# A change to a kernel

A Trainium2 kernel in raw Bass. Each change is traced through the code before it is run; then its result is given, and at the end why.

## The inputs

From the reference program:

~~~python
kernel_name = 'mk_early_fusion_d2_tok_img1024_r4_dbd7f9'
~~~

The reference program's inputs, by name, type and shape:

~~~text
x: float32 [16, 96, 96, 3]
txt: float32 [16, 77, 256]
L0_tok_W_proj: float32 [256, 768]
L0_tok_b_proj: float32 [256]
L0_tok_pos_emb: float32 [36, 256]
L0_attn_qkv_w: float32 [256, 768]
L0_attn_qkv_b: float32 [768]
L0_attn_out_w: float32 [256, 256]
L0_attn_out_b: float32 [256]
L0_ffn_up: float32 [8, 512, 256]
L0_ffn_gate: float32 [8, 512, 256]
L0_ffn_down: float32 [8, 256, 512]
L0_ffn_router: float32 [8, 256]
L0_ffn_w_up_s: float32 [512, 256]
L0_ffn_w_gate_s: float32 [512, 256]
L0_ffn_w_down_s: float32 [256, 512]
L1_attn_in_proj_w: float32 [512, 256]
L1_attn_in_proj_b: float32 [512]
L1_attn_conv_w: float32 [256, 1, 4]
L1_attn_conv_b: float32 [256]
L1_attn_x_proj_w: float32 [96, 256]
L1_attn_x_proj_b: float32 [96]
L1_attn_dt_proj_w: float32 [256, 64]
L1_attn_dt_proj_b: float32 [256]
L1_attn_A_log: float32 [1, 16]
L1_attn_D_param: float32 [256]
L1_attn_out_proj_w: float32 [256, 256]
L1_attn_out_proj_b: float32 [256]
L1_attn_skip_proj_w: float32 [256, 256]
L1_attn_skip_proj_b: float32 [256]
L1_ffn_clip_x: float32 [1]
L1_ffn_clip_down: float32 [1]
L1_ffn_w_gate: float32 [704, 256]
L1_ffn_w_up: float32 [704, 256]
L1_ffn_w_down: float32 [256, 704]
~~~

## The kernel

This version passes the check below. Parts that the changes do not touch are left out, as marked.

~~~python
from contextlib import ExitStack
import numpy as np
import concourse.bass as bass
from concourse import mybir
F32 = mybir.dt.float32
BF16 = mybir.dt.bfloat16
I32 = mybir.dt.int32
ALU = mybir.AluOpType
ACT = mybir.ActivationFunctionType
AX = mybir.AxisListType
P = 128
B, IMG, TXT, D = 16, 36, 77, 256
S = IMG + TXT
SROWS = S // 16 * 16
ATTN_LOADS = 9
T = B * S
KT = D // P
PATCH = 768
PK = PATCH // P
HEADS, HD = 16, 16
QUADS = HEADS // 4
HT8 = P // HD
EXPERTS, HID = 8, 512
HT = HID // P
EPS = 1e-5
LN_OPS, LN_VAR = 11, 7
CHOICE_OPS = 6
WORK = 9472
NEG = -1e30
UP, GATE, DOWN, EW = 0, KT * HID, 2 * KT * HID, 2 * KT * HID + HT * D
STATES, TAPS, RANK = 16, 4, 64
GB = 2
GROUPS = B // GB
N = GB * S
CHUNKS = STATES // 2
FFN, FT, FP = 704, 6, 128
FLAST = FFN - (FT - 1) * FP
QMAX = 127.0
ROUND = 1.5 * 2.0 ** 23
S4 = S + S % 2
AT_CONV, AT_SILU, AT_RANK, AT_RANK_OUT, AT_DT, AT_SOFTPLUS, AT_STEPS = 0, 1, 2, 3, 4, 4, 5
AT_GATE, AT_OUT, AT_RESID = 1, 1, 2
AT_NORMALISE, AT_TURN, AT_IN, AT_PAD = 4, 5, 6, 7
OPENING = 1
AT_SKIP = (3, 4)
FIRST_SEQS, OTHER_SEQS = slice(0, GB), slice(GB, B)
BUT_ONE_SEQS, ONE_SEQ = slice(0, B - 1), slice(B - 1, B)
ROUTER_BANKS = (0, 1, 3, 4)
TAIL_SEQS = 4
# ... lines 50 to 55 stand in the diff
C_ID, C_MQ, C_UP = 0, 128, 128 + S
C_REP = C_UP + S
C_E8 = C_REP + 32
C_K128 = C_E8 + EXPERTS
NK128 = (T + ETILE - 1) // ETILE
C_TILE = C_K128 + NK128
C_RES = C_TILE + ETILES
C_RES8 = C_RES + EXPERTS * B
C_TOKEN = C_RES8 + EXPERTS
C_NOBODY = C_TOKEN + B
NCONST = C_NOBODY + 1
class Seq:
    def __init__(self, eng, sem, base=0):
        self.eng, self.sem, self.base, self.n = eng, sem, base, 0
    def done(self, instruction):
        instruction.then_inc(self.sem, 1)
        self.n += 1
    def wait(self):
        self.eng.wait_ge(self.sem, self.base + self.n)
    def step(self, instruction):
        self.done(instruction)
        self.wait()
def build(nc, a, out):
    ctx = ExitStack()
    with ctx:
        def sb(name, shape, dt=F32):
            return ctx.enter_context(nc.sbuf_tensor(name, shape, dt))
        def sem(name):
            return ctx.enter_context(nc.semaphore(name))
        ps = ctx.enter_context(nc.psum_tensor("ps", [P, 8, 512], F32))
# ... lines 86 to 92 stand in the diff
        round_at = sb("round_at", [P, 2])
        stats = sb("stats", [S, B, 6])
        lnt = sb("lnt", [S, 6, B])
        mean = sb("mean", [S, B])
        rstd = sb("rstd", [S, B])
        shift = sb("shift", [S, B])
        arena = sb("arena", [P, EXPERTS * EW])
        work = sb("work", [P, WORK])
        ident = const[:, C_ID:C_ID + P]
        def psb(bank):
            return ps[:, bank, :].bitcast(BF16)
        def decay_ps(n):
            return ps[:, 4 + n, 0:KT * N].rearrange("p (q s) -> p q s", s=S)
        def view(store, at, shape, parts=P):
            n = int(np.prod(shape))
            v = store[0:parts, at:at + n]
            if len(shape) > 1:
                names = "abcd"[:len(shape)]
                v = v.rearrange(f"p ({' '.join(names)}) -> p {' '.join(names)}", **{k: s for k, s in zip(names[1:], shape[1:])})
            return v
        class Place:
            def __init__(self, store, at=0):
                self.store, self.at = store, at
            def take(self, shape, parts=P):
                v = view(self.store, self.at, shape, parts)
                self.at += int(np.prod(shape))
                assert self.at <= self.store.shape[1], self.at
                return v
        pl = Place(arena)
        patches = pl.take((PK, B * IMG))
        tok_w = pl.take((PK, D))
        tok_bias = pl.take((KT,))
        pos = pl.take((KT, IMG))
        tokT = pl.take((KT, B * IMG))
        pl = Place(work)
        qk_w = pl.take((KT, 2 * KT, P))
        qk_b = pl.take((2 * KT,))
        v_w = pl.take((KT, D))
        v_b = pl.take((D,), S)
        o_w = pl.take((KT, D))
        o_b = pl.take((D,), S)
        head_mask = pl.take((2,))
        xn = pl.take((D,), S)
        xT = pl.take((KT, S))
        qkT = pl.take((2 * KT, S))
        negmax = pl.take((HEADS,), S)
        vh = [pl.take((HEADS, 32), S) for _ in range(2)]
        probs = pl.take((QUADS, 4, S), S)
        probsT = pl.take((QUADS, 4, S), S)
        attn = pl.take((QUADS, S))
        rsum = pl.take((HEADS, 1), S)
        attn_n = pl.take((D,), S)
        attn_nT = pl.take((KT, S))
        assert pl.at <= WORK - D - 1
        zero = view(work, WORK - D - 1, (D + 1,))
        sh_w = sb("sh_w", [P, EW])
        xn2_all = sb("xn2", [P, B, D + 1])
        xn2_named = xn2_all[0:S]
        xn2 = xn2_named[:, :, 0:D]
# ... lines 152 to 157 stand in the diff
        rtop = pl.take((B, 1), S)
        rpick = pl.take((B, EXPERTS), S)
        chosen = pl.take((B, EXPERTS), S)
        prefix = pl.take((B, EXPERTS), S)
        total = pl.take((EXPERTS, B), S)
        summed = pl.take((EXPERTS, B), S)
        etiles = pl.take((EXPERTS, NK128), S)
        ecount = pl.take((EXPERTS,), S)
        esum = pl.take((EXPERTS,), S)
        ebase = pl.take((EXPERTS,), S)
        tile_ge = pl.take((ETILES, EXPERTS), S)
        tile_e = pl.take((ETILES,), S)
        slotf = pl.take((B,), S)
        s_gate = pl.take((2, 4 * S))
        raw_d = view(work, pl.at, (KT, FFN))
        s_hT = pl.take((HT, 4 * S))
        chosenb = sb("chosenb", [S, B, EXPERTS], BF16)
        upperb = sb("upperb", [S, S], BF16)
        onesb = sb("onesb", [S, S], BF16)
        slot = sb("slot", [S, B], I32)
        tile_expert = sb("tile_expert", [1, ETILES], I32)
        xg_named = [pl.take((D + 1,)) for _ in range(2)]
        xg = [t[:, 0:D] for t in xg_named]
        xgT = [pl.take((KT, ETILE)) for _ in range(2)]
        e_gate = [pl.take((HID,)) for _ in range(2)]
        e_h = [pl.take((HID,)) for _ in range(2)]
        e_hT = pl.take((HT, ETILE))
        e_y = [pl.take((D,)) for _ in range(2)]
        w_int = [pl.take((D // 2,), FP).bitcast(BF16) for _ in range(2)]
        slot_token = sb("slot_token", [P, ETILES], I32)
        apart = sb("apart", [P, ETILES])
        slots_in = nc.dram_tensor("slots_in", (SLOTS, D + 1), F32).ap()
        answers_e = nc.dram_tensor("answers_e", (T + SLOTS, D), F32).ap()
        pl = Place(sh_w)
        in_w = pl.take((KT, 2 * D))
        in_b = pl.take((2 * KT,))
        conv_w = pl.take((KT, TAPS))
        conv_b = pl.take((KT,))
        rank_w = pl.take((KT, RANK))
        rank_b = pl.take((1,), RANK)
        bc_w = pl.take((KT, 96))
# ... lines 199 to 207 left out
        pl = Place(xT2_flat)
# ... lines 209 to 232 left out
        guq = sb("guq", [P, KT, 2 * FT * FP], BF16)
        gq, uq = guq[:, :, 0:FT * FP], guq[:, :, FT * FP:2 * FT * FP]
        dq = sb("dq", [FP, FT, D], BF16)
        wscale = sb("wscale", [P, 3, FT])
        winv = sb("winv", [P, 2 * FT])
        clips = sb("clips", [P, 2])
        clip_sig = sb("clip_sig", [P, 2])
        raw_gu = xn2_all[0:FP, :, 0:D]
        pl = Place(arena)
        hid = pl.take((FT, T), FP)
# ... lines 243 to 257 left out
        xqT = pl.take((KT * T // 2,)).bitcast(BF16).rearrange("p (k t) -> p k t", k=KT)
        pl4 = Place(work)
        hq = pl4.take((FT * T // 2,), FP).bitcast(BF16).rearrange("p (m t) -> p m t", m=FT)
        const_in, tok_in, txt_in, attn_in = sem("const_in"), sem("tok_in"), sem("txt_in"), sem("attn_in")
        cast_done, pool_set = sem("cast_done"), sem("pool_set")
# ... lines 263 to 266 left out
        score_ps, negmax_ready = sem("score_ps"), sem("negmax_ready")
# ... lines 268 to 285 left out
        xn3_ready, x3T_ps, x3T_ready, xin_ps, res_ps = sem("xn3_ready"), sem("x3T_ps"), sem("x3T_ready"), sem("xin_ps"), sem("res_ps")
        xpad_ready, res_ready, conv_ps, xc_ready = sem("xpad_ready"), sem("res_ready"), sem("conv_ps"), sem("xc_ready")
        proj_ps, proj_ready, dt_ps, softplus_ready = sem("proj_ps"), sem("proj_ready"), sem("dt_ps"), sem("softplus_ready")
        sp_step, bc_step, bc3_ready, delta_ready, dx_ready = (sem("sp_step"), sem("bc_step"), sem("bc3_ready"), sem("delta_ready"),
                                                              sem("dx_ready"))
        b_ps, decay_ready, c_out, c_in = sem("b_ps"), sem("decay_ready"), sem("c_out"), [sem("c_in0"), sem("c_in1")]
        drive_ready, state_ready, read_ready, read_used = sem("drive_ready"), sem("state_ready"), sem("read_ready"), sem("read_used")
        yT_ready, ssm_ps, resid3_ready = sem("yT_ready"), sem("ssm_ps"), sem("resid3_ready")
        pair_ready, decay_zero, shift_ready = sem("pair_ready"), sem("decay_zero"), sem("shift_ready")
        patch_in = [sem(f"patch_in{n}") for n in range(PK // 2)]
        clip_in, ffn_d_in = sem("clip_in"), sem("ffn_d_in")
        ffn_in, wq_step, wq_ready, wqT_ps, wqT_ready = sem("ffn_in"), sem("wq_step"), sem("wq_ready"), sem("wqT_ps"), sem("wqT_ready")
        f_step, xn4_ready, amax_ready, amaxT_ps, scale_ready, scale_ps = (sem("f_step"), sem("xn4_ready"), sem("amax_ready"),
                                                                      sem("amaxT_ps"), sem("scale_ready"), sem("scale_ps"))
        dscale_ready, dscaleT_ps, clip_exp = sem("dscale_ready"), sem("dscaleT_ps"), sem("clip_exp")
        xq_ready, xqT_ps, xqT_ready = sem("xq_ready"), sem("xqT_ps"), sem("xqT_ready")
        fgate_ps, fup_ps, fgate_ready = sem("fgate_ps"), sem("fup_ps"), sem("fgate_ready")
        hid_even, hid_odd, fup_ready = sem("hid_even"), sem("hid_odd"), sem("fup_ready")
        hmax_ready, hq_even, hq_odd, fdown_ps, fy_ready, final_ready = (sem("hmax_ready"), sem("hq_even"), sem("hq_odd"),
                                                                     sem("fdown_ps"), sem("fy_ready"), sem("final_ready"))
        fscale_ready = sem("fscale_ready")
        xmax_ready, xround, xclip, hround, hclip = sem("xmax_ready"), sem("xround"), sem("xclip"), sem("hround"), sem("hclip")
        gathered, resid2_ready = [sem(f"gathered{n}") for n in range(B // 4)], sem("resid2_ready")
        block = ctx.enter_context(nc.Block())
        @block.sync
        def _(sp):
            for part in range(PK // 2):
                k = slice(2 * part, 2 * part + 2)
                sp.dma_start(tok_w[:, k, :], a["tok_w"][:, k, :]).then_inc(patch_in[part], 16)
                sp.dma_start(patches[:, k, :], a["patches"][:, k, :]).then_inc(patch_in[part], 16)
            sp.dma_start(tok_bias, a["tok_b"]).then_inc(tok_in, 16)
            sp.dma_start(pos, a["pos"]).then_inc(tok_in, 16)
            sp.dma_start(const[:, :], a["const"]).then_inc(const_in, 16)
            sp.dma_start(resid[IMG:S, :, :], a["txt"].rearrange("b s d -> s b d")).then_inc(txt_in, 16)
            for dst, name in ((qk_w, "qk_w"), (qk_b, "qk_b"), (v_w, "v_w"), (o_w, "o_w"), (head_mask, "head_mask")):
                sp.dma_start(dst, a[name]).then_inc(attn_in, 16)
            for dst, name in ((v_b, "v_b"), (o_b, "o_b")):
                sp.dma_start(dst[0:SROWS], a[name].broadcast_to([SROWS, D])).then_inc(attn_in, 16)
                sp.dma_start(dst[SROWS:S], a[name]).then_inc(attn_in, 16)
            for c, name in enumerate(("clip_x", "clip_h")):
                sp.dma_start(clips[:, c:c + 1], a[name].broadcast_to([P, 1])).then_inc(clip_in, 16)
# ... lines 327 to 333 stand in the diff
            for e in range(EXPERTS):
                sp.dma_start(arena[:, e * EW:(e + 1) * EW], a["ex_w"][e]).then_inc(experts_in, 16)
            sp.wait_ge(scattered, 16 * B)
            def load_tile(j, par, first):
                if not first:
                    sp.wait_ge(xgT_ps, j - 1)
                    sp.wait_ge(token_kept, 3 * j - 3)
                sp.dma_start(xg_named[par], slots_in[bass.ds(j * ETILE, ETILE), :]).then_inc(xg_in[par], 16)
            load_tile(0, 0, True)
            load_tile(1, 1, True)
            for n, name in enumerate(("f_gate", "f_up")):
                sp.dma_start(raw_gu[:, n * FT:(n + 1) * FT, :], a[name]).then_inc(ffn_in, 16)
            sp.wait_ge(sdown_ps, 8)
            for dst, name in ((in_w, "in_w"), (in_b, "in_b"), (conv_w, "conv_w"), (conv_b, "conv_b"), (rank_w, "rank_w"),
                              (rank_b, "rank_b"), (bc_w, "bc_w"), (bc_b, "bc_b"), (dt_w, "dt_w"), (dt_b, "dt_b"),
                              (d_par, "d_par"), (out_w, "out_w"), (skip_w, "skip_w"), (outskip_b, "outskip_b")):
                sp.dma_start(dst, a[name]).then_inc(ssm_in, 16)
            sp.dma_start(raw_d, a["f_down"]).then_inc(ffn_d_in, 16)
            sp.dma_start(a_neg, a["a_log"].broadcast_to([P, STATES])).then_inc(ssm_in, 16)
            with sp.Fori(0, (ETILES - 2) // 2) as i:
                j = 2 * i
                for par in range(2):
                    load_tile(j + par + 2, par, False)
            sp.wait_ge(wq_ready, 2 * FT)
            for par in range(2):
                sp.wait_ge(ey_out[par], 16 * (ETILES // 2))
            for n in range(B // 4):
                theirs = answers_e[4 * n * S:4 * (n + 1) * S].rearrange("(b s) d -> s b d", s=S)
                for rows in (slice(0, SROWS), slice(SROWS, S)):
                    sp.dma_start(xn2[rows, 4 * n:4 * n + 4, :], theirs[rows]).then_inc(gathered[n], 16)
            for g in range(GROUPS):
                par = g % 2
                sp.wait_ge(proj_ready, 4 * g + 2)
                sp.dma_start(c_rows[par], bc[STATES:2 * STATES, :]).then_inc(c_out, 16)
                sp.wait_ge(c_out, 16 * (g + 1))
                if g >= 2:
                    sp.wait_ge(read_ready, CHUNKS * (g - 1) + 2)
                sp.dma_start(c_all[par], c_rows[par].unsqueeze(0).broadcast_to([P, STATES, N])).then_inc(c_in[par], 16)
            for n in range(B // 2):
                sp.wait_ge(final_ready, 2 * n + 2)
                for rows in (slice(0, SROWS), slice(SROWS, S)):
                    sp.dma_start(out[2 * n:2 * n + 2, rows].rearrange("b s d -> s b d"), resid[rows, 2 * n:2 * n + 2, :]).then_inc(out_done, 16)
            sp.wait_ge(out_done, 16 * B)
        def pool_attention(pool):
            def spread_keys(b):
                pool.wait_ge(qk_ready, b + 1)
                pool.tensor_tensor(kz, qkT[:, KT:2 * KT, :].unsqueeze(2).broadcast_to([P, KT, 2, S]),
                                   head_mask.unsqueeze(1).unsqueeze(3).broadcast_to([P, KT, 2, S]), ALU.mult).then_inc(kz_ready, 1)
# ... lines 382 to 401 left out
        def pool_ssm(pool):
            def split(g, par):
                pool.wait_ge(proj_ready, 4 * g + 4)
                mid, low = slice(32, 64), slice(64, 96)
# ... lines 406 to 410 left out
            def step(g, par, c_loads, more=True):
                for c in range(CHUNKS):
# ... lines 413 to 422 left out
                    pool.tensor_tensor(read[kp], state[kp], c_all[par][:, 2 * c:2 * c + 2, :].unsqueeze(2).broadcast_to([P, 2, KT, N]), ALU.mult)\
# ... lines 424 to 435 left out
        @block.gpsimd
        def _(pool):
# ... lines 438 to 450 left out
            def keep_tokens(j):
                pool.wait_ge(xg_in[j % 2], 16 * (j // 2) + 16)
                named = xg_named[j % 2][:, D:D + 1]
                pool.tensor_scalar(apart[:, j:j + 1], named, float(T), float(P * j), ALU.is_ge, ALU.mult).then_inc(token_kept, 1)
# ... lines 455 to 470 left out
        def act_rstd(act, turn, seqs=slice(0, B), load=True):
# ... lines 472 to 477 left out
        def act_attention(act):
# ... lines 479 to 481 left out
            def exps(b, r):
                act.wait_ge(negmax_ready, QUADS * b + r + 1)
# ... lines 484 to 487 left out
            def turn_probs(b, r):
                act.wait_ge(probsT_ps, QUADS * b + r + 1)
                act.activation(probsT[:, r], ps[0:S, 3 + r, 0:4 * S].rearrange("p (j s) -> p j s", j=4), ACT.Copy).then_inc(turned_act, 1)
            def outputs(b):
                act.wait_ge(av_ps, b + 1)
                act.activation(attn, ps[:, 7, 0:QUADS * S].rearrange("p (r s) -> p r s", r=QUADS), ACT.Copy).then_inc(attn_copied, 1)
# ... lines 494 to 496 left out
            def step(b, back=True, more=True):
# ... lines 498 to 502 left out
                for r in range(1, QUADS):
# ... lines 504 to 571 left out
        def act_weights_down(act):
            for n in range(FT // 2):
                act.wait_ge(wqT_ps, 2 * FT + n + 1)
                for m in range(2 * n, 2 * n + 2):
                    rows = slice(0, FP if m < FT - 1 else FLAST)
                    last = act.activation(dq[rows, m, :], ps[rows, 1 + n, m % 2 * D:(m % 2 + 1) * D], ACT.Copy)
                last.then_inc(wqT_ready, 1)
        def act_ffn(act):
# ... lines 580 to 611 left out
            for piece in range(B // 2):
                if piece + 1 < B // 2:
                    round_hid(piece + 1)
                if piece % 2 == 1:
                    act.wait_ge(hclip, piece + 1)
                    cols = slice(2 * piece * S, (2 * piece + 2) * S)
                    act.activation(hq[:, :, cols], hid[:, :, cols], ACT.Identity, bias=round_at[0:FP, 1:2]).then_inc(hq_odd, 1)
        def act_ssm(act):
# ... lines 620 to 648 left out
            def projections(g, par, first=False):
# ... lines 650 to 653 left out
                for dst, rows in ((bc, 96), (bc_hi, 96), (bc3[par], 32)):
                    act.activation(dst[0:rows, :], ps[0:rows, 0, N:2 * N], ACT.Identity, bias=bc_b[0:rows, :]).then_inc(proj_ready, 1)
# ... lines 656 to 710 left out
            with act.Fori(0, (GROUPS - 4) // 2) as i:
                for half in range(2):
                    step(2 * i + 1 + half, 1 - half)
            step(GROUPS - 3, 1)
            step(GROUPS - 2, 0, turn_next=False)
            step(GROUPS - 1, 1, more=False, turn_next=False)
        @block.scalar
        def _(act):
            act_tokens(act)
            act_rstd(act, 0)
            act.wait_ge(clip_in, 2 * 16)
            act.activation(clip_sig[:, :], clips[:, :], ACT.Exp, scale=-1.0).then_inc(clip_exp, 1)
            act_attention(act)
            act_router(act)
            act_shared(act)
            act_experts(act)
            act_weights_down(act)
            act_rstd(act, 3, FIRST_SEQS)
            act_ssm(act)
            act_rstd(act, 6, LAST_SEQS, load=False)
            act_ffn(act)
        def dve_layernorm(dve, turn, seqs=slice(0, B)):
            q = Seq(dve, dve_ln, LN_OPS * turn)
            me, qe, mo, qo = (stats[:, seqs, k] for k in (1, 2, 4, 5))
            q.done(dve.tensor_tensor(lnt[:, 0, seqs], me, mo, ALU.add))
            q.done(dve.tensor_tensor(lnt[:, 1, seqs], me, mo, ALU.subtract))
            q.done(dve.tensor_tensor(lnt[:, 2, seqs], qe, qo, ALU.add))
            q.wait()
            q.done(dve.tensor_scalar(mean[:, seqs], lnt[:, 0, seqs], 0.5, None, ALU.mult))
            q.done(dve.tensor_scalar(lnt[:, 2, seqs], lnt[:, 2, seqs], 1.0 / D, EPS, ALU.mult, ALU.add))
            q.step(dve.tensor_tensor(lnt[:, 1, seqs], lnt[:, 1, seqs], lnt[:, 1, seqs], ALU.mult))
            q.step(dve.scalar_tensor_tensor(out=lnt[:, 2, seqs], in0=lnt[:, 1, seqs], scalar=0.25, in1=lnt[:, 2, seqs], op0=ALU.mult, op1=ALU.add))
            assert q.n == LN_VAR
            dve.wait_ge(act_ln, 2 * turn + 2)
            y, v, t = lnt[:, 3, seqs], lnt[:, 2, seqs], lnt[:, 4, seqs]
            q.step(dve.tensor_tensor(t, y, y, ALU.mult))
            q.step(dve.tensor_tensor(t, t, v, ALU.mult))
            q.step(dve.tensor_scalar(t, t, -0.5, 1.5, ALU.mult, ALU.add))
            q.step(dve.tensor_tensor(rstd[:, seqs], y, t, ALU.mult))
            assert q.n == LN_OPS
# ... lines 751 to 757 stand in the diff
            for m in range(KT):
# ... lines 759 to 765 stand in the diff
                    h = B // 2 * IMG
                    dve.tensor_tensor(tokT[:, m, c * h:(c + 1) * h].rearrange("p (b n) -> p b n", n=IMG),
                                      ps[:, 2 * m + c, 0:h].rearrange("p (b n) -> p b n", n=IMG),
                                      pos[:, m, :].unsqueeze(1).broadcast_to([P, B // 2, IMG]), ALU.add).then_inc(tokT_ready, 1)
            dve.wait_ge(txt_in, 16)
            for b in range(B):
                dve.wait_ge(img_ready, b // 2 + 1)
                dve.bn_stats(stats[:, b, :], resid[:, b, :]).then_inc(stats_done, 1)
            dve.wait_ge(stats_done, B)
        def dve_attention(dve):
            def normalise(b, first=False):
                if not first:
                    dve.wait_ge(xnT_ps, b)
                dve.tensor_scalar(xn, resid[:, b, :], mean[:, bass.ds(b, 1)], rstd[:, bass.ds(b, 1)], ALU.subtract, ALU.mult).then_inc(xn_ready, 1)
            def queries_keys(b):
                dve.wait_ge(qk_ps, b + 1)
                dve.tensor_tensor(qkT, ps[:, 1, 0:2 * KT * S].rearrange("p (t s) -> p t s", t=2 * KT),
                                  qk_b.unsqueeze(2).broadcast_to([P, 2 * KT, S]), ALU.add).then_inc(qk_ready, 1)
            def values(b, par):
                dve.wait_ge(v_ps, b + 1)
                dve.tensor_tensor(vh[par][:, :, 0:HD], ps[0:S, 0, 0:D].rearrange("p (h e) -> p h e", h=HEADS),
                                  v_b.rearrange("p (h e) -> p h e", h=HEADS), ALU.add).then_inc(v_ready, 1)
            def maxima(b):
                for r in range(QUADS):
                    dve.wait_ge(score_ps, QUADS * b + r + 1)
                    dve.tensor_reduce(negmax[:, 4 * r:4 * r + 4].unsqueeze(2), ps[0:S, 3 + r, 0:4 * S].rearrange("p (j s) -> p j s", j=4),
                                      AX.X, ALU.max, negate=True).then_inc(negmax_ready, 1)
            def turn_probs(b, r):
                dve.wait_ge(probsT_ps, QUADS * b + r + 1)
                dve.tensor_copy(probsT[:, r], ps[0:S, 3 + r, 0:4 * S].rearrange("p (j s) -> p j s", j=4)).then_inc(turned_dve, 1)
            def weigh(b):
                dve.wait_ge(attnT_ps, b + 1)
                heads = ps[0:S, 2, :].rearrange("p (h e) -> p h e", h=HEADS)
                dve.reciprocal(rsum, heads[:, :, HD:HD + 1]).then_inc(rsum_ready, 1)
                dve.wait_ge(rsum_ready, b + 1)
                dve.tensor_tensor(attn_n.rearrange("p (h e) -> p h e", h=HEADS), heads[:, :, 0:HD],
                                  rsum.broadcast_to([S, HEADS, HD]), ALU.mult).then_inc(attn_ready, 1)
            def add_resid(b):
                dve.wait_ge(oproj_ps, b + 1)
                dve.wait_ge(bias_added, b + 1)
# ... lines 806 to 844 left out
        def dve_router(dve):
# ... lines 846 to 852 left out
            q.step(dve.tensor_tensor(rpick, logits, rtop.broadcast_to([S, B, EXPERTS]), ALU.is_equal))
            e8 = const[0:S, C_E8:C_E8 + EXPERTS].unsqueeze(1).broadcast_to([S, B, EXPERTS])
            q.step(dve.tensor_tensor(rpick, rpick, e8, ALU.mult))
            q.step(dve.tensor_reduce(rtop, rpick, AX.X, ALU.min))
            q.step(dve.tensor_tensor(chosen, rtop.broadcast_to([S, B, EXPERTS]), e8, ALU.is_equal))
            assert q.n == CHOICE_OPS
            dve.tensor_copy(chosenb[:, :, :], chosen).then_inc(chosen_ready, 1)
        def dve_slots(dve):
# ... lines 861 to 864 left out
            q.step(dve.tensor_tensor_scan(summed.rearrange("p e b -> p (e b)"), const[0:S, C_RES:C_RES + EXPERTS * B],
                                          total.rearrange("p e b -> p (e b)"), 0.0, ALU.mult, ALU.add))
            q.step(dve.tensor_tensor(etiles, summed[:, :, B - 1:B].broadcast_to([S, EXPERTS, NK128]),
                                     const[0:S, C_K128:C_K128 + NK128].unsqueeze(1).broadcast_to([S, EXPERTS, NK128]), ALU.is_gt))
            q.step(dve.tensor_reduce(ecount, etiles, AX.X, ALU.add))
            q.step(dve.tensor_tensor_scan(esum, const[0:S, C_RES8:C_RES8 + EXPERTS], ecount, 0.0, ALU.mult, ALU.add))
            q.done(dve.tensor_tensor(ebase, esum, ecount, ALU.subtract))
            q.done(dve.tensor_tensor(summed, summed, total, ALU.subtract))
            q.step(dve.tensor_tensor(tile_ge, const[0:S, C_TILE:C_TILE + ETILES].unsqueeze(2).broadcast_to([S, ETILES, EXPERTS]),
                                     esum.unsqueeze(1).broadcast_to([S, ETILES, EXPERTS]), ALU.is_ge))
            q.step(dve.tensor_reduce(tile_e, tile_ge, AX.X, ALU.add))
            q.done(dve.tensor_scalar(tile_expert[:, :], tile_e[0:1, :], float(EXPERTS - 1), None, ALU.min))
            q.step(dve.scalar_tensor_tensor(out=summed, in0=ebase.unsqueeze(2).broadcast_to([S, EXPERTS, B]), scalar=float(ETILE),
# ... lines 878 to 1034 left out
        def dve_ssm_tables(dve):
# ... lines 1036 to 1042 left out
            dve.tensor_copy(pick, const[0:96, C_REP:C_REP + 32].unsqueeze(2).broadcast_to([96, 32, P])).then_inc(pick_done, 1)
        def dve_ssm(dve):
# ... lines 1045 to 1068 left out
            def drives(g, c, par):
# ... lines 1070 to 1073 left out
                dve.tensor_tensor(drive[kp], dx[par].unsqueeze(1).broadcast_to([P, 2, KT, N]),
                                  ps[:, 2 + kp, 0:2 * N].rearrange("p (n s) -> p n s", n=2).unsqueeze(2).broadcast_to([P, 2, KT, N]),
# ... lines 1076 to 1133 left out
        @block.vector
# ... lines 1135 to 1150 left out
                        for k in range(2 * part, 2 * part + 2):
                            last = pe.matmul(ps[:, 2 * m + c, 0:h], tok_w[:, k, m * P:(m + 1) * P], patches[:, k, c * h:(c + 1) * h],
                                             start=k == 0, stop=k == PK - 1)
                        if part == PK // 2 - 1:
                            last.then_inc(tok_ps, 1)
            pe.wait_ge(tokT_ready, 4)
            pe.wait_ge(const_in, 16)
            for pair in range(B // 2):
                bank = 4 + pair % 4
                if pair >= 4:
                    pe.wait_ge(img_ready, pair - 3)
                for r in range(2):
                    for m in range(KT):
                        b = 2 * pair + r
                        last = pe.transpose(ps[0:IMG, bank, r * D + m * P:r * D + (m + 1) * P], tokT[:, m, b * IMG:(b + 1) * IMG], ident)
                last.then_inc(tokback_ps, 1)
        def pe_attention(pe):
            def turn_x(b, after_v=True):
                pe.wait_ge(xn_ready, b + 1)
                if after_v:
                    pe.wait_ge(v_ready, b)
                for k in range(KT):
                    last = pe.transpose(ps[:, 0, k * S:(k + 1) * S], xn[:, k * P:(k + 1) * P], ident[0:S, 0:S])
                last.then_inc(xnT_ps, 1)
            def queries_keys(b):
                pe.wait_ge(xT_ready, b + 1)
                for t in range(2 * KT):
                    for k in range(KT):
                        last = pe.matmul(ps[:, 1, t * S:(t + 1) * S], qk_w[:, k, t, :], xT[:, k, :],
                                         start=k == 0, stop=k == KT - 1, skip_group_check=True)
                last.then_inc(qk_ps, 1)
            def values(b):
                for k in range(KT):
                    last = pe.matmul(ps[0:S, 0, 0:D], xT[:, k, :], v_w[:, k, :], start=k == 0, stop=k == KT - 1, skip_group_check=True)
                last.then_inc(v_ps, 1)
            def scores(b, first=False):
                pe.wait_ge(kz_ready, b + 1)
                for t in range(KT):
                    for r in range(QUADS):
                        if t == 0 and not first:
                            pe.wait_ge((turned_dve, turned_act)[r // 2], 2 * (b - 1) + r % 2 + 1)
# ... lines 1192 to 1200 stand in the diff
                    last = pe.transpose(ps[0:S, 3 + r, j * S:(j + 1) * S], probs[:, r, j, :], ident[0:S, 0:S])
                last.then_inc(probsT_ps, 1)
            def weighted(b, par):
                pe.wait_ge(v_ready, b + 1)
                pe.wait_ge(turned_dve, 2 * b + 2)
                pe.wait_ge(turned_act, 2 * b + 2)
                for r in range(QUADS):
                    for j in range(4):
                        c = slice(32 * j, 32 * j + 32)
                        last = pe.matmul(ps[c, 7, r * S:(r + 1) * S], vh[par][:, 4 * r + j, :], probsT[:, r, j, :],
                                         start=True, stop=True, tile_position=(0, 32 * j), skip_group_check=True)
                last.then_inc(av_ps, 1)
            def turn_heads(b, first=False):
                pe.wait_ge(attn_copied, b + 1)
                if not first:
                    pe.wait_ge(resid1_ready, b)
                for r in range(QUADS):
                    last = pe.transpose(ps[0:S, 2, r * P:(r + 1) * P], attn[:, r, :], ident)
                last.then_inc(attnT_ps, 1)
            def turn_back(b):
                pe.wait_ge(attn_ready, b + 1)
                for k in range(KT):
                    last = pe.transpose(ps[:, 2, k * S:(k + 1) * S], attn_n[:, k * P:(k + 1) * P], ident[0:S, 0:S])
                last.then_inc(attn_nT_ps, 1)
            def project(b):
                pe.wait_ge(attn_nT_ready, b + 1)
                for k in range(KT):
                    last = pe.matmul(ps[0:S, 2, 0:D], attn_nT[:, k, :], o_w[:, k, :], start=k == 0, stop=k == KT - 1)
                last.then_inc(oproj_ps, 1)
            def step(b, par, back=True, more=True, first_back=False):
                scores(b, first=not back)
                if back:
                    weighted(b - 1, 1 - par)
                if more:
                    turn_x(b + 1)
                turn_probs(b, 0)
                if more:
                    queries_keys(b + 1)
                turn_probs(b, 1)
                if back:
                    turn_heads(b - 1, first_back)
                turn_probs(b, 2)
                if more:
                    values(b + 1)
                turn_probs(b, 3)
                if back:
# ... lines 1247 to 1253 stand in the diff
            queries_keys(0)
            values(0)
            step(0, 0, back=False)
            step(1, 1, first_back=True)
            with pe.Fori(0, (B - 4) // 2) as i:
                for half in range(2):
                    step(2 * i + 2 + half, half)
            step(B - 2, 0)
            step(B - 1, 1, more=False)
            weighted(B - 1, 1)
            turn_heads(B - 1)
            for b in range(TAIL_SEQS):
                pe_turn2(pe, b)
            turn_back(B - 1)
            pe.wait_ge(moe_in, 32)
            for b in range(TAIL_SEQS):
                pe_score(pe, b)
            project(B - 1)
        def pe_score(pe, b):
            pe.wait_ge(xT2_ready, b + 1)
            for k in range(KT):
                last = pe.matmul(ps[0:S, 7, b * EXPERTS:(b + 1) * EXPERTS], xT2[:, k, b * S:(b + 1) * S], router_w[:, k, :],
                                 start=k == 0, stop=k == KT - 1, skip_group_check=True)
            last.then_inc(logits_ps, 1)
        def pe_turn2(pe, b):
            pe.wait_ge(xn2_ready, b + 1)
            if b >= 4:
                pe.wait_ge(xT2_ready, b - 3)
            for k in range(KT):
                last = pe.transpose(ps[:, ROUTER_BANKS[b % 4], k * S:(k + 1) * S], xn2[:, b, k * P:(k + 1) * P], ident[0:S, 0:S])
            last.then_inc(xn2T_ps, 1)
        def pe_router(pe):
            for b in range(TAIL_SEQS, B):
                if b == B - 1:
                    for earlier in range(TAIL_SEQS, B - 2):
                        pe_score(pe, earlier)
                pe_turn2(pe, b)
            for b in range(B - 2, B):
                pe_score(pe, b)
        def pe_counts(pe):
# ... lines 1294 to 1297 left out
        def pe_shared(pe):
            pe.wait_ge(xT2_ready, B)
            def group(g, between=None):
                for m in range(HT):
# ... lines 1302 to 1305 left out
                    for bank, at, done in ((3 + 2 * par, GATE, sgate_ps), (4 + 2 * par, UP, sup_ps)):
                        for k in range(KT):
                            last = pe.matmul(ps[:, bank, 0:4 * S], sh_w[:, at + k * HID + m * P:at + k * HID + (m + 1) * P],
# ... lines 1309 to 1311 left out
                for pair in range(2):
                    pe.wait_ge(sresid_ready, 2 * g + pair + 1)
                    for r in range(2):
                        for m in range(HT):
                            b = 2 * pair + r
                            last = pe.matmul(ps[0:S, pair, r * D:(r + 1) * D], s_hT[:, m, b * S:(b + 1) * S],
                                             sh_w[:, DOWN + m * D:DOWN + (m + 1) * D], start=m == 0, stop=m == HT - 1,
                                             skip_group_check=True)
# ... lines 1320 to 1331 left out
        def pe_experts(pe):
# ... lines 1333 to 1337 left out
            def gate_up(j, par, j_before=None):
                e = expert(j)
                pe.wait_ge(xgT_ready, j + 1)
                for bank, at, done in ((3 - 2 * par, GATE, egate_ps), (4 - 2 * par, UP, eup_ps)):
                    for k in range(KT):
                        last = pe.matmul(ps[:, bank, :], xgT[par][:, k, :], arena[:, bass.ds(e * EW + at + k * HID, HID)],
                                         start=k == 0, stop=k == KT - 1)
                    last.then_inc(done, 1)
                    if at == GATE and j_before is not None:
# ... lines 1347 to 1382 left out
        def pe_weights(pe, w, par):
            pe.wait_ge(wq_ready, w + 1)
            pe.wait_ge(wqT_ready, w + 2)
            for k in range(KT):
                last = pe.transpose(psb(7)[:, k * FP:(k + 1) * FP], w_int[par][:, k * P:(k + 1) * P], identb[0:FP, 0:FP])
            last.then_inc(wqT_ps, 1)
        def pe_weights_down(pe):
            pe.wait_ge(wq_ready, 2 * FT + 1)
            pe.wait_ge(eh_ready, ETILES)
            for n in range(FT // 2):
                for m in range(2 * n, 2 * n + 2):
                    rows = FP if m < FT - 1 else FLAST
                    for k in range(KT):
                        at = m % 2 * D + k * P
                        last = pe.transpose(ps[0:rows, 1 + n, at:at + P], raw_d[:, k, m * FP:m * FP + rows], ident)
                last.then_inc(wqT_ps, 1)
        def pe_ffn(pe):
            def keep_busy(products):
                for _ in range(products):
                    pe.matmul(ps[:, 4, 0:4 * S], identb[:, :], xqT[:, 0, 0:4 * S], start=True, stop=True)
# ... lines 1403 to 1408 left out
            for g in range(FG):
                pe.wait_ge(xq_ready, g + 1)
                for k in range(KT):
                    if g > 1:
                        pe.wait_ge(xqT_ready, KT * (g - 2) + k + 1)
                    for r in range(4):
                        last = pe.transpose(psb(2 * (g % 2) + k)[:, r * S4:r * S4 + S], xqb[g % 2][:, r, k * P:(k + 1) * P], identb[0:S, 0:S])
# ... lines 1416 to 1431 left out
            for k in range(KT):
                last = pe.matmul(ps[:, 6, k * P:(k + 1) * P], onesf[:, :], diag_d[:, k, :], start=True, stop=True, skip_group_check=True)
            last.then_inc(dscaleT_ps, 1)
            keep_busy(12)
            for b in range(B):
# ... lines 1437 to 1439 left out
                for m in range(FT):
                    rows = slice(0, FP if m < FT - 1 else FLAST)
                    last = pe.matmul(ps[0:S, b % 4, 0:D], hq[rows, m, b * S:(b + 1) * S], dq[rows, m, :], start=m == 0, stop=m == FT - 1)
                last.then_inc(fdown_ps, 1)
        def pe_ssm(pe):
# ... lines 1445 to 1452 left out
            def project_in(g, par, half, first=False):
# ... lines 1454 to 1456 left out
                for m in range(half * KT, half * KT + KT):
                    for k in range(KT):
                        last = pe.matmul(ps[:, 1 - m // KT, m % KT * N:(m % KT + 1) * N], in_w[:, k, m * P:(m + 1) * P], x3T[par][:, k, :],
                                         start=k == 0, stop=k == KT - 1, skip_group_check=True)
                    if m % KT == KT - 1:
                        last.then_inc((xin_ps, res_ps)[m // KT], 1)
            def convolve(g):
                pe.wait_ge(xpad_ready, KT * g + KT)
                for m in range(KT):
                    for t in range(TAPS):
                        last = pe.matmul(ps[:, 1, m * N:(m + 1) * N], conv_diag[:, m, t, :], xpad[:, m, :, t:t + S],
                                         start=t == 0, stop=t == TAPS - 1, skip_group_check=True)
                last.then_inc(conv_ps, 1)
            def project_x(g, par):
                pe.wait_ge(xc_ready, KT * g + KT)
                pe.wait_ge(res_ready, KT * g + KT)
                for w, rows, at in ((rank_w, RANK, 0), (bc_w, 96, N)):
                    for k in range(KT):
                        last = pe.matmul(ps[0:rows, 0, at:at + N], w[:, k, :], xc[par][:, k, :], start=k == 0, stop=k == KT - 1,
                                         skip_group_check=True)
                last.then_inc(proj_ps, 1)
            def project_dt(g):
                pe.wait_ge(proj_ready, 4 * g + 1)
                for m in range(KT):
                    last = pe.matmul(ps[:, 1, m * N:(m + 1) * N], dt_w[:, m * P:(m + 1) * P], rankT, start=True, stop=True, skip_group_check=True)
                last.then_inc(dt_ps, 1)
            def spread(g, c, par):
# ... lines 1484 to 1488 left out
                for n in range(2):
                    last = pe.matmul(ps[:, 2 + kp, n * N:(n + 1) * N], pick[:, 2 * c + n, :], bc3[par], start=True, stop=True, skip_group_check=True)
                last.then_inc(b_ps, 1)
            def reduce(g, c, par):
                k, kp = g * CHUNKS + c, c % 2
                if c == 0:
                    pe.wait_ge(yT_ready, g + 1)
                    for m in range(KT):
                        pe.matmul(ps[:, 6, m * N:(m + 1) * N], d_diag[:, m, :], xc[par][:, m, :], start=m == 0, stop=False,
                                  skip_group_check=True)
                if c < CHUNKS - 1:
                    pe.wait_ge(pair_ready, (CHUNKS - 1) * g + c + 1)
                    pe.matmul(ps[:, 6, 0:KT * N], ident, read[kp][:, 0].rearrange("p k s -> p (k s)"), start=False,
                              stop=False, skip_group_check=True).then_inc(read_used, 1)
                else:
                    pe.wait_ge(read_ready, k + 3)
                    for n in range(2):
                        last = pe.matmul(ps[:, 6, 0:KT * N], ident, read[kp][:, n].rearrange("p k s -> p (k s)"), start=False,
                                         stop=n == 1, skip_group_check=True)
                    last.then_inc(read_used, 1)
            def skip(g, par, r):
                if r == 0:
                    pe.matmul(ps[0:S, 7, 0:GB * D].rearrange("p (b d) -> p b d", b=GB), ones2[:, 0:S],
                              outskip_b.unsqueeze(1).broadcast_to([2, GB, D]), start=True, stop=False, skip_group_check=True)
                for k in range(KT):
                    pe.matmul(ps[0:S, 7, r * D:(r + 1) * D], x3T[par][:, k, r * S:(r + 1) * S], skip_w[:, k, :], start=False,
                              stop=False, skip_group_check=True)
            def project_out(g):
                pe.wait_ge(yT_ready, g + 2)
                for r in range(GB):
                    for k in range(KT):
                        last = pe.matmul(ps[0:S, 7, r * D:(r + 1) * D], yT[:, k, r * S:(r + 1) * S], out_w[:, k, :], start=False,
                                         stop=k == KT - 1, skip_group_check=True)
# ... lines 1522 to 1572 left out
        @block.tensor
# ... lines 1574 to 1582 left out
def _constants():
    c = np.zeros((P, NCONST), np.float32)
    c[:, C_ID:C_ID + P] = np.eye(P)
    q, k = np.arange(S)[:, None], np.arange(S)[None, :]
    c[:S, C_MQ:C_MQ + S] = np.where(k > q, NEG, 0.0)
# ... lines 1588 to 1595 left out
    c[:, C_NOBODY] = T + np.arange(P)
# ... lines 1597 to 1599 left out
def _layout(x, n):
# ... lines 1601 to 1603 left out
    a["tok_w"] = _tiles(n["L0_tok_W_proj"].T)
    a["tok_b"] = n["L0_tok_b_proj"].reshape(KT, P).T
    a["pos"] = _tiles(n["L0_tok_pos_emb"].T)
# ... lines 1607 to 1609 left out
    a["qk_b"] = qkv_b[:2 * D].reshape(2 * KT, P).T
    heads = np.array([8 * (j // 2) + 2 * r + j % 2 for r in range(QUADS) for j in range(4)])
# ... lines 1612 to 1615 left out
    a["router_w"] = _tiles(n["L0_ffn_router"].T)
    def expert(gate, up, down):
        return np.concatenate([_tiles(w.T).reshape(P, -1) for w in (up, gate, down)], axis=1)
# ... lines 1619 to 1622 left out
    a["in_w"], a["in_b"] = _tiles(m["in_proj_w"].T), m["in_proj_b"].reshape(2 * KT, P).T
    a["conv_w"] = m["conv_w"].reshape(KT, P, TAPS).transpose(1, 0, 2)
    a["conv_b"] = m["conv_b"].reshape(KT, P).T
    a["rank_w"], a["rank_b"] = _tiles(m["x_proj_w"][:RANK].T), m["x_proj_b"][:RANK, None]
    a["bc_w"] = _tiles(np.tile(m["x_proj_w"][RANK:], (3, 1)).T)
    a["bc_b"] = np.tile(m["x_proj_b"][RANK:], 3)[:, None]
    a["dt_w"], a["dt_b"] = m["dt_proj_w"].T, m["dt_proj_b"].reshape(KT, P).T
    a["a_log"], a["d_par"] = m["A_log"], m["D_param"].reshape(KT, P).T
    a["out_w"], a["skip_w"] = _tiles(m["out_proj_w"].T), _tiles(m["skip_proj_w"].T)
# ... lines 1632 to 1637 left out
    a["const"] = _constants()
# ... lines 1639 to 1650 left out
~~~

## The check

Each version is built for the chip and then run in the instruction-level simulator with its race detector on. The run must end, and the outputs must be finite and agree with the reference within bounds. A version can fail by a data race, a semaphore race, a deadlock, NaN or inf, wrong values, a read of memory that it has not written, or a refusal by the build. The simulator fills memory that was never written with NaN and refuses most reads of bytes that still belong to an earlier tile.

## Change 1, to the kernel above

~~~diff
--- before.py
+++ after.py
@@ -50,6 +50,7 @@
 FIRST_TURNS = (2, 7)
 EARLY_SEQS, LAST_SEQS = slice(0, B - GB), slice(B - GB, B)
 FG = 4
+CASTS = 3 + 2 * (P // 32) ** 2
 ETILE = 128
 ETILES = (T + EXPERTS * (ETILE - 1)) // ETILE
 SLOTS = ETILES * ETILE
@@ -86,7 +87,6 @@
         resid = sb("resid", [S, B, D])
         const = sb("const", [P, NCONST])
         identb = sb("identb", [P, P], BF16)
-        mask_q = sb("mask_q", [S, S], BF16)
         ones2 = sb("ones2", [2, P])
         ones = ones2[0:1, :]
         onesf = sb("onesf", [P, P])
@@ -152,6 +152,9 @@
         xT2_flat = sb("xT2", [P, KT * T])
         xT2 = xT2_flat[:, :].rearrange("p (k t) -> p k t", k=KT)
         kz = view(xT2_flat, 0, (KT, 2, S))
+        last_rows = KT * T - QUADS * S
+        pick_q = view(xT2_flat, last_rows, (QUADS * S // 2,)).bitcast(BF16).rearrange("p (r s) -> p r s", r=QUADS)
+        mask_q = view(xT2_flat, last_rows + QUADS * S // 2, (QUADS * S // 2,)).bitcast(BF16).rearrange("p (r s) -> p r s", r=QUADS)
         pl = Place(work)
         router_w = sb("router_w", [P, KT, EXPERTS])
         logits = pl.take((B, EXPERTS), S)
@@ -327,7 +330,7 @@
             for dst, name in ((router_w[:, :, :], "router_w"), (sh_w[:, :], "sh_w")):
                 sp.dma_start(dst, a[name]).then_inc(moe_in, 16)
             sp.wait_ge(pool_set, 1)
-            sp.wait_ge(cast_done, 4 + KT + 2)
+            sp.wait_ge(cast_done, CASTS + KT + 2)
             sp.dma_start(slots_in.rearrange("(t p) d -> p t d", p=P),
                          zero.unsqueeze(1).broadcast_to([P, ETILES, D + 1])).then_inc(slots_zeroed, 16)
             sp.wait_ge(tokback_ps, B // 2)
@@ -751,7 +754,11 @@
         def dve_tokens(dve):
             dve.wait_ge(const_in, 16)
             dve.tensor_copy(identb[:, :], ident).then_inc(cast_done, 1)
-            dve.tensor_copy(mask_q[:, :], const[0:S, C_MQ:C_MQ + S]).then_inc(cast_done, 1)
+            for r in range(QUADS):
+                for j in range(QUADS):
+                    at, block = slice(32 * r, 32 * r + 32), slice(32 * j, 32 * j + 32)
+                    dve.tensor_copy(pick_q[at, j, :], const[block, C_ID:C_ID + S]).then_inc(cast_done, 1)
+                    dve.tensor_copy(mask_q[at, j, :], const[block, C_MQ:C_MQ + S]).then_inc(cast_done, 1)
             dve.tensor_copy(upperb[:, :], const[0:S, C_UP:C_UP + S]).then_inc(cast_done, 1)
             dve.memset(onesb[:, :], 1.0).then_inc(cast_done, 1)
             dve.wait_ge(tok_in, 32)
@@ -759,7 +766,7 @@
                 dve.tensor_scalar(pos[:, m, :], pos[:, m, :], tok_bias[:, m:m + 1], None, ALU.add).then_inc(cast_done, 1)
             dve.tensor_copy(zero[:, D:D + 1], const[:, C_NOBODY:C_NOBODY + 1]).then_inc(cast_done, 1)
             dve.tensor_copy(xn2_named[:, :, D], const[0:S, C_TOKEN:C_TOKEN + B]).then_inc(cast_done, 1)
-            dve.wait_ge(cast_done, 4 + KT)
+            dve.wait_ge(cast_done, CASTS + KT)
             for m in range(KT):
                 for c in range(2):
                     dve.wait_ge(tok_ps, 2 * m + c + 1)
@@ -1192,9 +1199,14 @@
                         rows = slice(32 * r, 32 * r + 32)
                         pe.matmul(ps[0:S, 3 + r, 2 * t * S:2 * (t + 1) * S], qkT[rows, t, :], kz[rows, t, :, :],
                                   start=t == 0, stop=False, tile_position=(32 * r, 0), skip_group_check=True)
-                for r in range(QUADS):
-                    pe.matmul(ps[0:S, 3 + r, 0:4 * S], identb[0:S, 0:S], mask_q[:, :].unsqueeze(1).broadcast_to([S, 4, S]),
-                              start=False, stop=True, skip_group_check=True).then_inc(score_ps, 1)
+                for j in range(QUADS):
+                    for r in range(QUADS):
+                        rows, keys = slice(32 * r, 32 * r + 32), slice(32 * j, S)
+                        last = pe.matmul(ps[0:S, 3 + r, 0:4 * S].rearrange("p (h s) -> p h s", h=4)[:, :, keys], pick_q[rows, j, :],
+                                         mask_q[rows, j, keys].unsqueeze(1).broadcast_to([32, 4, S - 32 * j]), start=False,
+                                         stop=j == QUADS - 1, tile_position=(32 * r, 0), skip_group_check=True)
+                        if j == QUADS - 1:
+                            last.then_inc(score_ps, 1)
             def turn_probs(b, r):
                 pe.wait_ge(probs_ready, QUADS * b + r + 1)
                 for j in range(4):
@@ -1247,7 +1259,7 @@
                     turn_back(b - 1)
                     project(b - 1)
             pe.wait_ge(attn_in, ATTN_LOADS * 16)
-            pe.wait_ge(cast_done, 4)
+            pe.wait_ge(cast_done, CASTS)
             pe.wait_ge(pool_set, 7)
             pe.wait_ge(img_ready, B // 2)
             turn_x(0, after_v=False)
~~~

### Trace

1. The diff, hunk by hunk.
 - `CASTS = 3 + 2 * (P // 32) ** 2` is a new constant.
 - The SBUF tensor `mask_q` [S, S] BF16 is removed.
 - `pick_q` and a new `mask_q` become BF16 views of the tail of `xT2_flat`.
 - The sync queue's wait changes from `4 + KT + 2` to `CASTS + KT + 2` on `cast_done`.
 - `dve_tokens`: one mask copy becomes 32 copies, each incrementing `cast_done`.
 - `dve_tokens`: its own wait becomes `CASTS + KT`.
 - `scores`: four full-height mask matmuls become 16 row-tiled ones, into banks 3 to 6, with `score_ps` incremented at j = 3.
 - `pe_attention`: the opening wait on `cast_done` becomes `CASTS`.

2. Semaphore count. CASTS = 3 + 2·16 = 35. In Vector order the increments are `identb` (1), the r, j loop with 2 per trip over 16 trips (33), `upperb` (34) and `onesb` (35). The KT = 2 `pos` additions give 37, then `zero` and `xn2_named` give 39. The sync wait is 35 + 2 + 2 = 39, which is reachable and covers the last two copies. Vector waits for 37 and TensorE for 35. The Trainium skill (VectorE/ScalarE queue depths on the TensorE page) gives Vector a strict FIFO, so 35 covers the first 35 writes. Old relation: 4 + KT and 4 + KT + 2; each moved by 31, the net number of added copies (32 − 1). The counts agree.

3. Geometry. T = 16·113 = 1808 and KT·T = 3616 fp32 columns. `last_rows` = 3616 − 452 = 3164. `pick_q` takes 452 // 2 = 226 columns, 3164 to 3390, or 452 BF16 after the bitcast, split as 4 × 113. `mask_q` takes 3390 to 3616, exactly the end. `kz` holds KT·2·S = 452 columns, 0 to 452. Nothing overlaps and nothing is out of bounds. Row starts inside the BF16 views are j·113 elements, an odd count for j = 1, hence 226 bytes: 2-byte aligned, which is an element-aligned start.

4. Do the copies read written data? For j = 3, `block` is 96:128. `const[:, :]` is loaded over all 128 partitions by the `const_in` DMA, and `_constants` starts from zeros of P rows, so rows 113 to 127 are zero in both `C_ID:C_ID+S` and `C_MQ:C_MQ+S`. Vector waits for `const_in` at 16 first. Destination partitions are 32r to 32r+31 for r = 0..3, so all 128 partitions of both views are filled. Each copy has one SBUF input, so no two inputs start in different quadrants. The local name `block` lives in `dve_tokens` only; the decorators use the one in `build`.

5. Can something overwrite the tail while scores still read it? Column 3164 in the (k, t) view is k = 1, t = 1356 = 12·113, thus sequences 12 to 15 of k = 1. Before the last `scores(B - 1)`, the printed writer of this store is `kz` at 0 to 452. During the attention tail, `pe_turn2` runs for b = 0..3, whose `xT2` columns are 0 to 452 and 1808 to 2260, both below 3164. The copy for b = 12 follows an `xn2T_ps` increment from `pe_turn2(pe, 12)` in `pe_router`, issued on TensorE after every score matmul. The Trainium skill states that matmuls start and complete in program order, so that increment follows the final reads of `pick_q`. The evacuating lines themselves are left out; they can only have valid data after that increment. The SSM placements over `xT2_flat` are also left out, but would lie over an `xT2` still needed by `pe_shared` if written earlier.

6. Arithmetic. Pass j adds, at query q and key k, the sum over p in 0..31 of I[32j + p, q]·MQ[32j + p, k]. That is MQ[q, k] for q in block j and 0 otherwise. For j = 0, `keys` is 0:113, N = 4·113 = 452. For j = 1, 32:113, N = 324. For j = 3, 96:113, N = 68, and only q = 96..112 receive mask values. Are the skipped keys harmless? MQ is NEG only for k > q; a query in block j has q ≥ 32j, so any k < 32j has mask 0. The sum over four passes equals the old mask. NEG is finite in BF16, so products with 0 are zero, not NaN.

7. Accumulation bits. At t = 0 each bank 3 + r gets `start=True` on columns 0 to 226, clearing the bank's bits over the four quadrants that 113 outputs touch. t = 1 writes 226 to 452 with the bits clear, so it overwrites. The mask passes use `start=False` after both, and add everywhere. The `stop` flag is now set only on the columns of keys 96 to 112. Could the columns last touched with `stop=False` matter? The Trainium skill says of PSUM that `last_mm` has no observable effect, and the calls carry `skip_group_check=True`.

8. Row tiles and banks. Different row tiles may not write one bank and quadrant at once. Row tile 32r writes bank 3 + r alone, in the two t passes and in all four j passes: r = 0 bank 3, r = 3 bank 6. No bank sees two row tiles within `scores`. `tile_position=(32 * r, 0)` matches the operands' start partition 32r and output partition 0. Output [113, 4, L] and moving [32, 4, L] agree with L = 113 − 32j; both operands are BF16, with at most 452 output columns in one bank.

9. Readers of the scores. `score_ps` gains four per sequence, in order r = 0..3 at j = 3. `maxima` waits for 4b + r + 1, so for b = 0, r = 0 the value 1 arrives after bank 3's fourth pass. The remaining passes write banks 4 to 6, while Vector reads bank 3. The next writer of bank 3 is `turn_probs(b, 0)`, behind `probs_ready`. For the next sequence, the kept waits on `turned_dve` and `turned_act` at t = 0 guard the first write of each bank, and the mask passes come later on the same queue.

10. Weighing. No fault was found in count, bytes, arithmetic, banks or tile placement. The riskiest new access is the read of the aliased tail of `xT2_flat`; it is closed by `pe_turn2(pe, b)` for b ≥ 12, which comes after all scores and releases the `xT2` writes to those columns. What remains is small: unprinted early users of `xT2_flat`, or a build check on the partial `stop`. The forecast is that the version passes.

Verdict before the run: it passes the check (chance of passing: 90 in 100).

### Result

The version passed the check.

## Why change 1 passed

A near version failed with a data race:

~~~text
PsumBankConflict: PSUM bank conflict (core 0): PE WRITE(ps) and the earlier PE WRITE(ps) both use PSUM bank 3, partitions 0-31, and nothing orders them: the earlier instruction is PE instruction #77 and engine PE is only synchronized with PE instructions through #66. PSUM collision: two Tensor Engine matmuls from different row tiles (stationary operands at SBUF partitions 0 and 32, tiling mode 32x128) write the same PSUM bank quadrant (partitions 0-112 and 0-112) without ordering. The PE array runs different row tiles of one tiling mode concurrently; on trn2 this is NRT error 1004 (PSUM_COLLISION) at 4 or more fp32 columns per matmul and silently wrong sums at 1-2 columns.
[cut]
~~~

From that version to this one:

~~~diff
--- before.py
+++ after.py
@@ -757,7 +757,7 @@
             for r in range(QUADS):
                 for j in range(QUADS):
-                    at, block = slice(32 * ((j + r) % QUADS), 32 * ((j + r) % QUADS) + 32), slice(32 * j, 32 * j + 32)
-                    dve.tensor_copy(pick_q[at, r, :], const[block, C_ID:C_ID + S]).then_inc(cast_done, 1)
-                    dve.tensor_copy(mask_q[at, r, :], const[block, C_MQ:C_MQ + S]).then_inc(cast_done, 1)
+                    at, block = slice(32 * r, 32 * r + 32), slice(32 * j, 32 * j + 32)
+                    dve.tensor_copy(pick_q[at, j, :], const[block, C_ID:C_ID + S]).then_inc(cast_done, 1)
+                    dve.tensor_copy(mask_q[at, j, :], const[block, C_MQ:C_MQ + S]).then_inc(cast_done, 1)
             dve.tensor_copy(upperb[:, :], const[0:S, C_UP:C_UP + S]).then_inc(cast_done, 1)
             dve.memset(onesb[:, :], 1.0).then_inc(cast_done, 1)
@@ -1202,9 +1202,8 @@
                 for j in range(QUADS):
                     for r in range(QUADS):
-                        i = (j + r) % QUADS
-                        rows, keys = slice(32 * i, 32 * i + 32), slice(32 * j, S)
-                        last = pe.matmul(ps[0:S, 3 + r, 0:4 * S].rearrange("p (h s) -> p h s", h=4)[:, :, keys], pick_q[rows, r, :],
-                                         mask_q[rows, r, keys].unsqueeze(1).broadcast_to([32, 4, S - 32 * j]), start=False,
-                                         stop=j == QUADS - 1, tile_position=(32 * i, 0), skip_group_check=True)
+                        rows, keys = slice(32 * r, 32 * r + 32), slice(32 * j, S)
+                        last = pe.matmul(ps[0:S, 3 + r, 0:4 * S].rearrange("p (h s) -> p h s", h=4)[:, :, keys], pick_q[rows, j, :],
+                                         mask_q[rows, j, keys].unsqueeze(1).broadcast_to([32, 4, S - 32 * j]), start=False,
+                                         stop=j == QUADS - 1, tile_position=(32 * r, 0), skip_group_check=True)
                         if j == QUADS - 1:
                             last.then_inc(score_ps, 1)
~~~

The easiest place to break is the accumulation of four partial masks into one bank, because each pass uses only a 32-row tile. The TensorE skill page says that tiles with different row groups overlap, and the PSUM page says that two row tiles must not write one bank and quadrant at once.

The guard is `rows, keys = slice(32 * r, 32 * r + 32), slice(32 * j, S)` with `tile_position=(32 * r, 0)` and bank `3 + r`. Bank 3 gets row tile 0 for both score passes and all four mask passes, bank 4 gets row tile 32, and so on. To allow this, the copies place every block j in every row group r: `pick_q[at, j, :]` with `at` starting at 32·r.

The near version rotated the tile with `i = (j + r) % QUADS`. At j = 0 every bank still had its own tile, i = r. At j = 1, r = 0, bank 3 got i = 1, stationary partitions 32 to 63, after writes from row tile 0. That matches the message's bank 3 and partitions 0 and 32. The later write is likely that matmul; the earlier, PE instruction #77, is the j = 0 mask pass. The deciding rule is in the message and on the PSUM page.

On a chip. No chip run of this version is shown, and a pass in the simulator leaves that open.

The trace in hindsight. The forecast was right. Step 8 decided it: it pairs row tile 32r with bank 3 + r over the t passes and the j passes, which is exactly what the near version broke. Step 6 recounts correctly: widths 452, 324, 196 (not listed there) and 68, and the four passes rebuild the mask. Steps 2 and 3 also hold: 35, 37, 39, and 3164 to 3616.

Step 5 rested on left-out evacuation lines and on a guess about the SSM placements. Step 10 took the aliased tail as the riskiest access; the near version's run shows that the row tile per bank was at least as fragile. The pass settles, for the simulator only, the doubts about unprinted users of `xT2_flat` and about the partial `stop`.

To carry over. When a full-height matmul is split into row-tiled ones that accumulate in one PSUM bank, list the row tile of every write to each bank, earlier accumulating passes included; without a wait or an explicit drain between them, those of one tiling mode that share a quadrant should all use one row tile.
